# A change to a kernel

A Trainium2 kernel in raw Bass. Each change is traced through the code before it is run; then its result is given, and at the end why.

## The inputs

From the reference program:

~~~python
kernel_name = 'mk_perceiver_d2_seqx_r2_6d8007'
~~~

The reference program's inputs, by name, type and shape:

~~~text
x: float32 [32, 32, 512]
ctx_1024: float32 [32, 257, 512]
L0_xattn_Wq: float32 [512, 512]
L0_xattn_bq: float32 [512]
L0_xattn_Wk: float32 [512, 512]
L0_xattn_bk: float32 [512]
L0_xattn_Wv: float32 [512, 512]
L0_xattn_bv: float32 [512]
L0_attn_ln_gamma: float32 [512]
L0_attn_ln_beta: float32 [512]
L0_attn_w_qkv: float32 [3072, 512]
L0_attn_w_out: float32 [512, 1024]
L0_attn_b_out: float32 [512]
L0_ffn_gate_w: float32 [16, 512]
L0_ffn_gate_bias: float32 [16]
L0_ffn_w1: float32 [16, 256, 512]
L0_ffn_w2: float32 [16, 512, 256]
L0_ffn_w3: float32 [16, 256, 512]
L0_ffn_ws1: float32 [256, 512]
L0_ffn_ws2: float32 [512, 256]
L0_ffn_ws3: float32 [256, 512]
L1_xattn_W_Q: float32 [512, 512]
L1_xattn_b_Q: float32 [512]
L1_xattn_W_K: float32 [512, 512]
L1_xattn_b_K: float32 [512]
L1_xattn_W_V: float32 [512, 512]
L1_xattn_b_V: float32 [512]
L1_xattn_W_O: float32 [512, 512]
L1_xattn_b_O: float32 [512]
L1_attn_wq: float32 [512, 64]
L1_attn_wk: float32 [512, 64]
L1_attn_wv: float32 [512, 64]
L1_attn_fcq_w: float32 [64, 1024]
L1_attn_fcq_b: float32 [1024]
L1_attn_fck_w: float32 [64, 1024]
L1_attn_fck_b: float32 [1024]
L1_attn_fcv_w: float32 [64, 1024]
L1_attn_fcv_b: float32 [1024]
L1_attn_fco_w: float32 [1024, 512]
L1_attn_fco_b: float32 [512]
L1_ffn_w12: float32 [8, 2048, 512]
L1_ffn_w3: float32 [8, 512, 1024]
L1_ffn_gate_w: float32 [8, 512]
~~~

## The kernel

This version passes the check below. Parts that the changes do not touch are left out, as marked.

~~~python
from contextlib import ExitStack
import numpy as np
import concourse.bass as bass
from concourse import mybir
F32 = mybir.dt.float32
F32R = mybir.dt.float32r
U32 = mybir.dt.uint32
ALU = mybir.AluOpType
ACT = mybir.ActivationFunctionType
AX_X = mybir.AxisListType.X
P = 128
B, NQ, D = 32, 32, 512
S = 257
SE = 258
T = B * NQ
NT = T // P
SEQ = P // NQ
DC = D // P
HALF = 512
NHALF = T // HALF
DH = 64
HH = 8
E0, I0, K0 = 16, 256, 4
G0, GK0 = 4, 2
# ... lines 25 to 31 stand in the diff
LN_EPS = 1e-5
F_SIZE, R_SIZE = 74 * 256, 69 * 256
R_CROSS, R_FOLD, F_CROSS = 32 * 256, 37 * 256, 33 * 256
N_SIZE, L_NORM = 3328, 4
class Links:
    def __init__(self, engine, sem):
        self.engine, self.sem, self.done, self.turn, self.k, self.per = engine, sem, 0, 0, 0, 0
    def enter(self, turn, per):
        self.turn, self.per, self.k = turn * per, per, 0
    def leave(self, turns):
        assert self.k == self.per, (self.k, self.per)
        self.done, self.turn, self.k, self.per = self.done + turns * self.per, 0, 0, 0
    def link(self, instruction):
        instruction.then_inc(self.sem, 1)
        self.k += 1
        self.engine.wait_ge(self.sem, self.turn + (self.done + self.k))
        if not self.per:
            self.done, self.k = self.done + 1, 0
class Area:
    def __init__(self, tensor, size, at=0):
        self.tensor, self.size, self.at = tensor, size, at
    def take(self, *shape):
        n = int(np.prod(shape))
        at, self.at = self.at, self.at + n + n % 2
        assert self.at <= self.size, ("arena", self.at, self.size)
        ap = self.tensor[:, at:at + n]
        if len(shape) > 1:
            names = "abcd"[:len(shape)]
            ap = ap.rearrange(f"p ({' '.join(names)}) -> p {' '.join(names)}", **dict(zip(names, shape)))
        return ap
def routed_tiles(layer):
    return ((K0, K1)[layer] * T + (E0, E1)[layer] * (P - 1)) // P
def build(nc, d, out):
    with ExitStack() as ctx:
        def sb(name, shape, dt=F32):
            return ctx.enter_context(nc.sbuf_tensor(name, shape, dt))
        layer_sems = []
        def sem(name):
            layer_sems.append(nc.alloc_semaphore(name=name))
            return layer_sems[-1]
# ... lines 72 to 76 left out
                def _(eng):
                    numbers = sorted(s.num for s in layer_sems)
                    while numbers:
                        n = next((n for n, v in enumerate(numbers) if v != numbers[0] + n), len(numbers))
                        eng.sem_clear(range(numbers[0], numbers[0] + n))
                        numbers = numbers[n:]
# ... lines 83 to 96 left out
        banks = ctx.enter_context(nc.psum_tensor("banks", [P, 8, 512], F32))
        ones, earlier = sb("ones", [P, P], F32R), sb("earlier", [P, P], F32R)
        def mm3(psum, lh, ll, rh, rl, first=True, last=True):
# ... lines 100 to 105 left out
        def row_statistics(eng, sem_added, count, passed, n):
            eng.wait_ge(sem_added, count)
            eng.sem_inc(passed, 1)
            dve.bn_stats(stats[:, n, :], x[:, n, :])
        def layer_norm(tag, affine=None, ahead=None, keep=None):
            f = Area(na, N_SIZE)
            L = 4
            xn = keep or [f.take(D) for _ in range(L)]
# ... lines 114 to 117 left out
            s_xn, s_xa, s_turned, s_hi, s_lo, s_links = (
# ... lines 119 to 133 left out
                def _(eng):
                    if ahead:
                        programs, loads, splits = ahead
                        programs[0](eng, loads)
                @block.gpsimd
                def _(eng):
                    if ahead:
                        programs, loads, splits = ahead
                        programs[2](eng, splits)
# ... lines 143 to 209 left out
                def _(eng):
                    for n in range(NT):
                        wait_normed(eng, n)
                        if n >= L:
                            eng.wait_ge(s_lo, n - L + 1)
                        for c in range(DC):
                            ins = pe.transpose(banks[:, n % L, c * P:(c + 1) * P], xn[n % LX][:, c * P:(c + 1) * P], ident[:])
                        ins.then_inc(s_turned, 1)
        def split_programs(tag, weights, staging):
            s_ld = [sem(f"{tag}_weight{k}") for k in range(len(weights))]
            s_hi = [sem(f"{tag}_high{k}") for k in range(len(weights))]
            s_w = [sem(f"{tag}_split{k}") for k in range(len(weights))]
            slots = len(staging)
# ... lines 223 to 231 left out
            def low(eng, which=range(len(weights))):
                for k in which:
                    hi, lo, _ = weights[k]
# ... lines 235 to 240 left out
        def gain_loads(eng=None):
# ... lines 242 to 247 left out
        def cross_one_head():
# ... lines 249 to 253 left out
            staging = [f.take(DC, D) for _ in range(3)]
# ... lines 255 to 260 left out
            xn = [n_area.take(D) for _ in range(4)]
# ... lines 262 to 274 left out
            s_mom, s_root, s_xn, s_turned, s_hi, s_lo, s_mm, s_out = (
# ... lines 276 to 279 left out
            def load_rows(eng, n, u):
                eng.dma_start(cl[u][0:SEQ, :], d["ctxLast"][bass.ds(SEQ * n, SEQ), :]).then_inc(s_cl[u], 16)
                for j in range(SEQ):
                    eng.dma_start(cn[u][j], d["ctx"][SEQ * n + j, 0:2 * P, :]
                                  .rearrange("(k p) e -> p k e", p=P)).then_inc(s_ctx[u][j], 16)
            jobs = [(h, c) for h in range(NHALF) for c in range(DC)]
            L, MB = 4, 4
# ... lines 287 to 289 left out
            with nc.sbuf_tensor("ra_fold", [P, R_FOLD], F32R) as ra2:
# ... lines 291 to 293 left out
                with nc.Block() as block:
# ... lines 295 to 307 left out
                    def _(eng):
# ... lines 309 to 312 left out
                        pool.affine_select(out=ident[:], in_=ident[:], compare_op=ALU.not_equal, fill=1.0,
                                           base=0, pattern=[[-1, P]], channel_multiplier=1).then_inc(s_id, 1)
# ... lines 315 to 404 left out
                        def turn(n):
                            eng.wait_ge(s_xn, n + 1)
                            if n >= L:
                                eng.wait_ge(s_lo, n - L + 1)
                            for c in range(DC):
                                ins = pe.transpose(banks[:, n % L, c * P:(c + 1) * P], xn[n % L][:, c * P:(c + 1) * P], ident[:])
                            ins.then_inc(s_turned, 1)
# ... lines 412 to 426 left out
            with nc.sbuf_tensor("fa_cross", [P, F_CROSS], F32) as fa2:
# ... lines 428 to 432 left out
                    def _(eng):
                        load_turned(eng, 1, 1)
                        load_rows(eng, 1, 1)
# ... lines 436 to 479 left out
                    def _(eng):
                        gain_loads(eng)
                        with eng.Fori(0, NT // 2 - 1) as i:
                            for u in range(2):
                                n = 2 * i + u
                                eng.wait_ge(s_sc, SEQ * n + 3 * SEQ)
                                load_turned(eng, n + 2, u)
                                eng.wait_ge(s_pv, SEQ * n + 2 * SEQ)
                                load_rows(eng, n + 2, u)
                    @block.gpsimd
                    def _(eng):
                        pool.memset(own, 1.0).then_inc(s_own, 1)
                        eng.wait_ge(s_own, 1)
                        pool.affine_select(out=own, in_=own, compare_op=ALU.is_ge, fill=0.0, base=0,
                                           pattern=[[-NQ, SEQ]], channel_multiplier=1).then_inc(s_own, 1)
                        eng.wait_ge(s_own, 2)
                        pool.affine_select(out=own, in_=own, compare_op=ALU.is_gt, fill=0.0, base=NQ,
                                           pattern=[[NQ, SEQ]], channel_multiplier=-1).then_inc(s_own, 1)
# ... lines 498 to 647 left out
        def self_attention(tag, low_rank):
            scale = float(DH) ** -0.5
            HD = HH * DH
# ... lines 651 to 700 left out
                def _(eng):
                    first_half[1][0](eng)
                    constant_loads(eng)
                @block.gpsimd
                def _(eng):
                    first_half[1][2](eng, (0, 1))
                    constants(eng)
                @block.scalar
                def _(eng):
                    for j, (h, k) in enumerate(jobs):
                        eng.wait_ge(s_mm, j + 1)
                        own = slice(0, DH if k else P)
                        act.activation((rqk, rv)[k][0][own, h * HALF:(h + 1) * HALF], banks[own, j, :],
                                       ACT.Copy).then_inc(s_hi, 1)
                        if j == 0:
                            first_half[1][1](eng, (0, 1))
                @block.vector
                def _(eng):
                    for j, (h, k) in enumerate(jobs):
                        eng.wait_ge(s_hi, j + 1)
                        tok, own = slice(h * HALF, (h + 1) * HALF), slice(0, DH if k else P)
                        dve.tensor_tensor((rqk, rv)[k][1][own, tok], banks[own, j, :],
                                          (rqk, rv)[k][0][own, tok].bitcast(F32), ALU.subtract)
                    wide = ones[DH:P, 0:1].bitcast(F32).to_broadcast([P - DH, T])
                    dve.tensor_copy(rv[0][DH:P, :], wide)
                    dve.tensor_scalar(rv[1][DH:P, :], wide, -1.0, None, ALU.add)
                @block.tensor
                def _(eng):
                    eng.wait_ge(s_w[0], 1)
                    for j, (h, k) in enumerate(jobs):
                        tok = slice(h * HALF, (h + 1) * HALF)
                        for c in range(DC):
                            ins = mm3(banks[:, j, :], w64[0][:, c, k * P:(k + 1) * P], w64[1][:, c, k * P:(k + 1) * P],
                                      xh[:, c, tok], xl[:, c, tok], c == 0, c == DC - 1)
                        ins.then_inc(s_mm, 1)
# ... lines 736 to 771 left out
        def half_of_heads(tag, low_rank, hh, scale, HD, EC, bo, pb, mask, ss, bqc, bkc, rqk, rv, buffers, programs,
# ... lines 773 to 781 left out
            with nc.Block() as block:
                rest = ((2,) if low_rank else (1, 2, 3)) if hh == 0 else None
                @block.sync
                def _(eng):
                    if hh:
                        programs[1][0](eng)
                    elif not low_rank:
                        programs[0](eng, (3,))
                        constant_loads(eng)
                @block.gpsimd
                def _(eng):
                    if hh:
                        programs[1][2](eng)
                    else:
                        if not low_rank:
                            constants(eng)
                        programs[2](eng, rest)
                @block.scalar
                def _(eng):
                    if hh:
                        programs[1][1](eng)
                    else:
                        programs[1](eng, rest)
# ... lines 805 to 816 left out
                def _(eng):
                    for j, (k, e, h) in enumerate(jobs):
                        if j >= NB:
                            eng.wait_ge(s_out, j - NB + 1)
                        cols, tok = slice(e * P, (e + 1) * P), slice(h * HALF, (h + 1) * HALF)
                        eng.wait_ge(s_w[0 if low_rank else k], 1)
                        if low_rank:
                            rows = slice(DH * k, DH * k + DH)
# ... lines 825 to 854 left out
            with nc.Block() as block:
                if hh == 0:
                    @block.sync
                    def _(eng):
                        following[0][0](eng)
                else:
                    @block.sync
                    def _(eng):
                        layer = int(low_rank)
                        for rows in (sorted_rows[layer], y_scratch[layer]):
                            wide = rows.rearrange("(j p) d -> p j d", p=P)
                            eng.dma_start(wide, zeros[:, 0:rows.shape[1]].unsqueeze(1)
                                          .to_broadcast(wide.shape)).then_inc(s_zeroed[layer], 16)
# ... lines 868 to 888 left out
                def _(eng):
# ... lines 890 to 913 left out
                    def blocks(n, u):
                        eng.wait_ge(s_tr, n + 1)
                        for j in range(SEQ):
                            rows = slice(NQ * j, NQ * j + NQ)
# ... lines 918 to 931 left out
                def _(eng):
# ... lines 933 to 960 left out
                    def add(n, u):
# ... lines 962 to 964 left out
                        dve.tensor_tensor(x[:, n, :], banks[:, 4 * u, :], x[:, n, :], ALU.add).then_inc(s_xa, 1)
# ... lines 966 to 981 left out
                def _(eng):
                    eng.sem_inc(s_s, LEAD)
                    eng.sem_inc(s_v, LEAD)
                    eng.sem_inc(s_o, LEAD)
                    def scores(n, u):
                        eng.wait_ge(s_qk, n + 1)
                        eng.sem_inc(s_began, 1)
                        for c in range(EC):
                            for j in range(SEQ):
                                own = slice(NQ * j, NQ * j + NQ)
                                for k in range(2):
                                    rows = slice(DH * k, DH * k + DH)
# ... lines 994 to 1006 left out
                    def p_v(n, u):
                        eng.wait_ge(s_vg, n + 1)
                        eng.wait_ge(s_pb, n + 1)
                        for h in range(HH):
                            rows = slice(DH * (h % 2), DH * (h % 2) + DH)
# ... lines 1012 to 1033 left out
        class Plan:
            def __init__(self, layer):
# ... lines 1036 to 1055 left out
                self.count = f.take(self.routed)
                self.offset = f.take(self.offsets, self.routed)
                E = self.experts
                self.end, self.expert = f.take(E), f.take(E)
                self.tiles, self.before, self.tri, self.ids = f.take(E), f.take(E), f.take(E, E), f.take(E)
# ... lines 1061 to 1066 stand in the diff
                self.sorted = sorted_rows[layer]
            def place(self, n):
                e, q = divmod(n, self.units)
                return (e * self.offsets + q // self.group) % self.groups * self.group * UNIT + q % self.group * UNIT
            def raw(self, n):
                if n < self.preloaded:
                    return self.staging[n], self.s_ld[n], 16
                if n < self.slots:
                    return tails[self.place(n) // UNIT][:, 3 * D:UNIT], self.s_fill[n - self.preloaded], 16
                b, k = (n - self.slots) % self.staged, (n - self.slots) // self.staged
                return self.staging[b], self.s_ld[b], 16 * (k + 1 + (b < self.preloaded))
# ... lines 1078 to 1088 stand in the diff
            tri, tiles, before = plan.tri, plan.tiles, plan.before
            gm, gk = f.take(NT, G0), f.take(NT, G0)
            mx, sm, rank = f.take(NT), f.take(NT), f.take(NT, E)
            first_slot = f.take(NT, E)
# ... lines 1093 to 1098 stand in the diff
            def compare(links, v, n, dst):
                a4, b4 = gt[:, :, 0:n, 0:n], eq[:, :, 0:n, 0:n]
                if n == E:
                    a4, b4 = gt, eq
# ... lines 1103 to 1108 left out
                links.link(dve.tensor_tensor(a4, a4, b4, ALU.add))
                links.link(dve.reduce_sum(dst, a4, AX_X))
            def load_gate(eng, _):
                if layer == 0:
                    eng.dma_start(gbias, d["L0_ffn_gate_bias"].partition_broadcast(P)).then_inc(s_ld, 16)
# ... lines 1114 to 1121 stand in the diff
                    act.activation(gate_high, gate, ACT.Copy).then_inc(s_gate, 1)
            def gate_lows(eng, _):
                pool.memset(gate, 0.0).then_inc(s_clear, 1)
                pool.memset(tri, 1.0).then_inc(s_tri, 1)
                for i in range(plan.offsets):
                    for g in range(plan.groups):
                        e = next(e for e in range(plan.groups) if ((e + plan.first) * plan.offsets + i) % plan.groups == g)
                        pool.memset(plan.rank_offset[:, i, e::plan.groups], float(g * plan.group * UNIT))
                eng.wait_ge(s_tri, 1)
                pool.affine_select(out=tri, in_=tri, compare_op=ALU.is_gt, fill=0.0, base=0,
# ... lines 1132 to 1137 stand in the diff
                eng.wait_ge(s_gate, 1)
                pool.tensor_tensor(gate_low, gate, gate_high.bitcast(F32), ALU.subtract).then_inc(s_gate, 1)
            layer_norm(norm, ahead=((load_gate, gate_highs, gate_lows), (0,), (0,)), keep=plan.xn)
            with nc.Block() as block:
# ... lines 1142 to 1147 stand in the diff
                    act.activation(logits[0:E].rearrange("e (h t) -> e h t", h=NHALF), banks[0:E, 4:4 + NHALF, :],
                                   ACT.Copy).then_inc(s_act, 1)
                    if layer == 0:
# ... lines 1151 to 1157 left out
                def _(eng):
# ... lines 1159 to 1171 left out
                    else:
# ... lines 1173 to 1175 left out
                        dve.tensor_tensor(t1, sel, mx.unsqueeze(2).to_broadcast([P, NT, E]),
                                          ALU.subtract).then_inc(s_in, 1)
                    compare(links, sel, E, rank)
                    dve.tensor_scalar(kept, rank, float(K), None, ALU.is_lt).then_inc(s_kept, 1)
# ... lines 1180 to 1232 left out
        def experts(tag, plan, w, to=None):
            STAGED = plan.staged
            U, R, K, FIRST_TILES = plan.units, plan.slots, plan.choices, plan.shared
            M = U // 2
            E, J = plan.experts, plan.routed
            units = U * plan.ranks
            y_dram = y_scratch[plan.layer]
            tiles = [("shared", t) for t in range(plan.shared)] + [("routed", j) for j in range(plan.routed)]
            TILES = len(tiles)
# ... lines 1242 to 1249 left out
            some, rank, end, nonempty, rank_end = (t.take(E) for _ in range(5))
# ... lines 1251 to 1253 left out
            mine = f.take(2, K)
            gh, gl = ([r.take(DC, P) for _ in range(2)] for _ in range(2))
            s_rows, s_stored = ([sem(f"{tag}_{n}{u}") for u in range(2)] for n in ("rows", "stored"))
            (s_hi, s_split, s_h, s_sg, s_hf, s_ht, s_hh, s_hl, s_y, s_kept, s_added, s_began, s_turned, s_xh, s_xl, s_links) = (
# ... lines 1258 to 1277 stand in the diff
                return tiles[i][0]
            def units_at(n):
                first = 2 * (n - 2) if plan.shared else START + 2 * n
                return [k for k in range(first, first + 2) if START <= k < R]
            def routed_before(i):
                return sum(kind == "routed" for kind, _ in tiles[:i])
            def shared_before(i):
                return sum(kind == "shared" for kind, _ in tiles[:i])
            def y_rows(k, t):
                pool.indirect_dma_start(x[:, t, :], None, y_dram, bass.IndirectOffsetOnAxis(
                    ap=plan.slot.bitcast(U32)[:, k, t:t + 1], axis=0), compute_op=ALU.add).then_inc(s_got[t], 16)
            def wait_stored(eng):
                for u in range(2):
                    eng.wait_ge(s_stored[u], 16 * ((plan.routed + 1 - u) // 2))
            with nc.Block() as block:
# ... lines 1293 to 1299 stand in the diff
                        if n >= R + STAGED:
                            eng.wait_ge(s_split, n - STAGED + 1)
                        elif n >= R and n - R < plan.preloaded:
                            eng.wait_ge(s_split, n - R + 1)
                        plan.load_unit(eng, w, n, e if r < E else E)
                    if to is not None:
                        s_out = sem("x_stored")
                        for half in range(2):
                            own = slice(half * NT // 2, (half + 1) * NT // 2)
                            for t in range(NT)[own]:
                                eng.wait_ge(s_got[t], 16 * K)
                            eng.dma_start(to[:, own, :], x[:, own, :]).then_inc(s_out, 16)
                        eng.wait_ge(s_out, 32)
                @block.gpsimd
                def _(eng):
                    for t in range(NT):
                        for k in range(K):
                            pool.indirect_dma_start(plan.sorted, bass.IndirectOffsetOnAxis(
                                ap=plan.slot.bitcast(U32)[:, k, t:t + 1], axis=0), plan.rows[:, t, :], None).then_inc(plan.s_scattered, 16)
                    eng.wait_ge(s_tables, 2)
                    eng.wait_ge(s_split, R)
                    eng.sem_inc(s_began, 1)
# ... lines 1322 to 1328 stand in the diff
                            eng.wait_ge(s_y, U * FIRST_TILES + q + 1)
                        else:
                            if q == 0 or at is None:
                                at = eng.value_load(plan.end.bitcast(U32)[0:1, e - plan.first:e - plan.first + 1], min_val=0,
                                                    max_val=U * TILES)
                            eng.wait_ge(s_y, at + (q + 1))
                        eng.sem_inc(s_began, 1)
                        pool.tensor_copy(hi, raw).then_inc(s_pair, 1)
                        eng.wait_ge(s_pair, n - R + 1)
                        pool.tensor_tensor(lo, raw, hi.bitcast(F32), ALU.subtract).then_inc(s_split, 1)
                    last = [eng.value_load(plan.stored.bitcast(U32)[0:1, u:u + 1], min_val=16, max_val=16 * J) for u in range(2)]
                    for u in range(2):
                        eng.wait_ge(s_stored[u], last[u])
                        eng.sem_inc(s_began, 1)
                    if plan.shared:
                        eng.wait_ge(s_added, plan.shared)
# ... lines 1345 to 1349 left out
                @block.scalar
                def _(eng):
                    def weights_high(n):
# ... lines 1353 to 1368 stand in the diff
                            eng.wait_ge(s_y, U * i + 2 * U)
                            if j >= 2:
                                eng.wait_ge(s_stored[j % 2], 16 * (j // 2))
                            eng.wait_ge(s_weighed, j + 1)
                            act.activation(ys[j % 2], banks[:, YB + i % 2, :], ACT.Copy,
# ... lines 1374 to 1376 left out
                    def count(i):
# ... lines 1378 to 1381 left out
                    def ready(m, needed):
                        eng.wait_ge(s_split, needed + (2 * m + 2))
                        eng.sem_inc(s_ready, 1)
                    def first_rows():
                        eng.wait_ge(s_tables, 2)
                        eng.wait_ge(plan.s_scattered, 16 * K * NT)
# ... lines 1388 to 1398 stand in the diff
                        for m in range(M):
                            n = M * i + m
                            eng.wait_ge(s_h, n + 1)
                            if n:
                                eng.wait_ge(s_hf, n)
                            act.activation(sg, banks[:, HB + n % 2, :].rearrange("p (u k t) -> p u k t", u=2, k=2)[:, :, 0, :],
                                           ACT.Silu).then_inc(s_sg, 1)
# ... lines 1406 to 1412 stand in the diff
                            if m < M - 1:
                                ready(m + 1, needed)
                            elif i + 1 < TILES:
                                ready(0, ahead)
# ... lines 1417 to 1420 left out
                        needed = ahead
                    keep_y(TILES - 1)
                    wait_stored(eng)
                @block.vector
# ... lines 1425 to 1436 stand in the diff
                        links.link(dve.reduce_sum(rank, pairs, AX_X))
                        links.link(dve.tensor_tensor(pairs, rank.unsqueeze(1).to_broadcast(square),
                                                     plan.ids.unsqueeze(2).to_broadcast(square), ALU.is_equal))
                        links.link(dve.tensor_tensor(pairs, pairs, nonempty.unsqueeze(1).to_broadcast(square), ALU.mult))
# ... lines 1441 to 1444 left out
                        eng.sem_inc(s_tables, 1)
                    def tile_tables(eng):
# ... lines 1447 to 1478 left out
                        eng.sem_inc(s_tables, 1)
                    def weigh_rows(j):
                        eng.wait_ge(s_rows[j % 2], 16 * (j // 2 + 1))
                        if j >= 2:
                            eng.wait_ge(s_weighed, j - 1)
                        row = xt[j % 2]
                        dve.scalar_tensor_tensor(mine[:, j % 2], row[:, D + K:D + 2 * K], plan.number[:, j:j + 1], row[:, D:D + K],
                                                 ALU.is_equal, ALU.mult).then_inc(s_mine, 1)
                        eng.wait_ge(s_mine, j + 1)
                        dve.reduce_sum(plan.slot_weight[:, j:j + 1], mine[:, j % 2], AX_X).then_inc(s_weighed, 1)
                    def rows_low(j):
                        eng.wait_ge(s_xh, j + 1)
                        dve.tensor_tensor(gl[j % 2], chunks(banks[:, XB, :]), gh[j % 2].bitcast(F32),
                                          ALU.subtract).then_inc(s_xl, 1)
                    def add_shared(i):
                        kind, t = tiles[i]
                        if kind == "shared":
                            eng.wait_ge(s_y, U * i + 2 * U)
                            dve.tensor_tensor(x[:, t, :], banks[:, YB + i % 2, :], x[:, t, :], ALU.add).then_inc(s_added, 1)
                    if plan.shared:
                        for n in range(START):
# ... lines 1500 to 1515 stand in the diff
                            up3 = banks[:, HB + n % 2, :].rearrange("p (u k t) -> p u k t", u=2, k=2)[:, :, 1, :]
                            dve.tensor_tensor(hf, up3, sg, ALU.mult).then_inc(s_hf, 1)
                            eng.wait_ge(s_ht, n + 1)
                            if n:
                                eng.wait_ge(s_y, U + 2 * n)
                            turned = banks[:, TB, 0:2 * P].rearrange("p (u t) -> p u t", u=2)
                            dve.tensor_copy(hh_, turned).then_inc(s_hh, 1)
# ... lines 1523 to 1528 stand in the diff
                            for k in units_at(n):
                                weights_low(k)
                            if plan.shared and n == 0:
                                tile_tables(eng)
                    if plan.layer == 0:
                        for t in range(NT):
                            eng.wait_ge(s_got[t], 16 * K)
                            dve.bn_stats(stats[:, t, :], x[:, t, :])
                @block.tensor
                def _(eng):
                    eng.sem_inc(s_y, U)
                    def turn(j):
                        eng.wait_ge(s_rows[j % 2], 16 * (j // 2 + 1))
                        if j:
                            eng.wait_ge(s_xl, j)
# ... lines 1544 to 1549 stand in the diff
                            kind, j = tiles[i]
                            if kind == "shared":
                                self.at = [h % plan.groups * plan.group * UNIT for h in range(plan.offsets)]
                            else:
                                self.at, self.tile = [], j
# ... lines 1555 to 1558 left out
                        def pair(self, m, low, at):
                            base, start = self.at[2 * m // plan.group], 2 * m % plan.group * UNIT
# ... lines 1561 to 1564 left out
                        def part(self, q, low, at, n):
                            base = self.at[q // plan.group]
# ... lines 1567 to 1570 left out
                    def up(i, m, wt, which):
                        kind, j = tiles[i]
                        n = M * i + m
                        if 0 in which:
# ... lines 1575 to 1578 left out
                            eng.wait_ge(s_ready, n + 1)
# ... lines 1580 to 1589 left out
                    def turn_h(n):
                        eng.wait_ge(s_hf, n + 1)
                        if n:
                            eng.wait_ge(s_hl, n)
                        for u in range(2):
                            ins = pe.transpose(banks[:, TB, u * P:(u + 1) * P], hf[:, u, :], ident[:])
                        ins.then_inc(s_ht, 1)
                    def down(i, m, wt):
                        eng.wait_ge(s_hl, M * i + m + 1)
                        if m == 0 and i >= 2:
                            if tiles[i - 2][0] == "routed":
# ... lines 1601 to 1608 left out
                    wts = [Weights(i) for i in range(TILES)]
                    def load_offsets(i, m):
                        if M == 1:
                            if i + 2 < TILES and kind_of(i) == kind_of(i + 2) == "routed":
                                wts[i + 2].load()
# ... lines 1614 to 1623 stand in the diff
                        for m in range(M):
# ... lines 1625 to 1630 stand in the diff
                                if rows:
                                    eng.wait_ge(s_tables, 2)
                                    for k in rows:
                                        wts[i + 1 + k].load()
# ... lines 1635 to 1647 left out
        def cross_heads():
# ... lines 1649 to 1656 left out
            staging = [f.take(DC, D) for _ in range(3)]
# ... lines 1658 to 1671 left out
            with nc.Block() as block:
# ... lines 1673 to 1687 left out
                def _(eng):
# ... lines 1689 to 1693 left out
                    pool.affine_select(out=own, in_=own, compare_op=ALU.is_ge, fill=0.0, base=0,
                                       pattern=[[-XD, 4]], channel_multiplier=1).then_inc(s_own, 1)
                    eng.wait_ge(s_own, 2)
                    pool.affine_select(out=own, in_=own, compare_op=ALU.is_gt, fill=0.0, base=XD,
                                       pattern=[[XD, 4]], channel_multiplier=-1).then_inc(s_own, 1)
# ... lines 1699 to 1702 left out
                def _(eng):
                    high(eng, (1, 2, 3))
# ... lines 1705 to 1719 left out
                def _(eng):
                    eng.wait_ge(s_w[0], 1)
                    for j, job in enumerate(jobs):
# ... lines 1723 to 1731 left out
                        else:
                            e, h = job
                            cols, tok = slice(e * P, (e + 1) * P), slice(h * HALF, (h + 1) * HALF)
# ... lines 1735 to 1758 left out
            with nc.Block() as block:
                @block.sync
                def _(eng):
                    with eng.Fori(0, B // 2 - 1) as i:
                        for u in range(2):
                            n = 2 * i + u + 2
                            eng.wait_ge(s_cl, n + 1)
                            eng.dma_start(stg[u][:, :, 0:S], d["ctxT"][n]).then_inc(s_ld[u], 16)
# ... lines 1767 to 1897 left out
                def _(eng):
                    eng.sem_inc(s_vp, 2)
                    eng.sem_inc(s_y, 1)
                    eng.sem_inc(s_sc, LEAD)
                    eng.sem_inc(s_pv, LEAD)
                    def keys_values(m, u, before=None):
# ... lines 1904 to 1907 left out
                        for e in range(DC):
                            if e >= 2:
                                eng.wait_ge(s_k, DC * m + (e - 1))
                            cols = slice(e * P, (e + 1) * P)
# ... lines 1912 to 1917 left out
                        for k in range(2):
                            eng.wait_ge(s_k, DC * m + (k + 3))
                            for c in range(DC):
                                rows = slice(k * P, (k + 1) * P)
# ... lines 1922 to 1924 left out
                    def scores(m, u):
# ... lines 1926 to 1929 left out
                        eng.sem_inc(s_began, 1)
                        for c in range(DC):
                            out = slice(XD * c, XD * c + XD)
                            for i in range(DC):
                                rows = slice(XD * i, XD * i + XD)
# ... lines 1935 to 1937 left out
                    def turn(g, j, after):
# ... lines 1939 to 1953 left out
                    def p_v(g, j):
# ... lines 1955 to 1958 left out
                        for i in range(DC):
                            for k in range(2):
                                for c in range(DC):
                                    own, cols = slice(XD * c, XD * c + XD), slice(i * P + XD * c, i * P + XD * c + XD)
# ... lines 1963 to 1990 left out
        for part in ("AB", "C", "DE", "F"):
            if not set(part) & set(d.get("stages", "ABCDEF")):
                continue
            with ExitStack() as stack:
                def area(name, shape, dt=F32):
# ... lines 1996 to 2015 stand in the diff
                else:
                    xh, xl = (area(name, [P, DC, T], F32R) for name in ("xh", "xl"))
                    fa, na, zeros = area("fa", [P, F_SIZE]), area("na", [P, N_SIZE]), area("zeros", [P, D + 8])
                    if part == "AB":
                        with nc.sbuf_tensor("ra_cross", [P, R_CROSS], F32R) as ra1:
# ... lines 2021 to 2033 left out
                def _(eng):
                    eng.dma_start(stored, x[:]).then_inc(s_out, 16)
                    eng.wait_ge(s_out, 16)
def layouts(i):
    def t(w):
        return np.swapaxes(w, -1, -2)
    def units(up1, up2, down):
        def up(w):
            return w.reshape(-1, P, DC, P).transpose(0, 3, 2, 1)
# ... lines 2043 to 2089 left out
~~~

## The check

Each version is built for the chip and then run in the instruction-level simulator with its race detector on. The run must end, and the outputs must be finite and agree with the reference within bounds. A version can fail by a data race, a semaphore race, a deadlock, NaN or inf, wrong values, a read of memory that it has not written, or a refusal by the build. The simulator fills memory that was never written with NaN and refuses most reads of bytes that still belong to an earlier tile.

## Change 1, to the kernel above

~~~diff
--- before.py
+++ after.py
@@ -25,7 +25,7 @@
 E1, I1, K1 = 8, 1024, 2
 XH, XD = 16, 32
 UNIT = 6 * D
-REST_R, TEMPS, TEMPS_R = 10 * 256, 43 * 256, 5 * 256
+REST_R = 10 * 256
 LEAD = 2
 FAR = 1e30
 MASKED = -3.4028234663852886e38
@@ -1061,6 +1061,8 @@
                 self.numbers, self.rank_offset = f.take(self.routed), f.take(self.offsets, E + 3)
                 self.small = f.take(64)
                 self.preloaded = self.first * U
+                self.early, self.split_early = U, 0 if self.shared else 4
+                self.lane = f.take(P)
                 self.s_ld = [sem(f"e{layer}_loaded{b}") for b in range(S_)]
                 self.s_fill = [sem(f"e{layer}_filled{n}") for n in range(self.preloaded, self.slots)]
                 self.s_zeroed, self.s_scattered = s_zeroed[layer], gather_sem(f"e{layer}_scattered")
@@ -1078,11 +1080,15 @@
             def load_unit(self, eng, w, n, expert):
                 dst, s_landed, _ = self.raw(n)
                 eng.dma_start(dst, w[expert * self.units + n % self.units]).then_inc(s_landed, 16)
+        def ring(plan, n):
+            at = plan.place(n)
+            return weights[:, at:at + 3 * D], weights[:, at + 3 * D:at + UNIT]
         def routing(tag, plan, norm, w):
             layer, E, K, J = plan.layer, plan.experts, plan.choices, plan.routed
             f, r = Area(temps, TEMPS), Area(temps_r, TEMPS_R)
             gate_high, gate_low, kept = r.take(DC, P), r.take(DC, P), r.take(NT, E)
-            gate, gbias = f.take(DC, P), f.take(E)
+            gate = f.take(DC, P) if plan.shared else plan.staging[0][:, 0:DC * P].rearrange("p (c e) -> p c e", c=DC)
+            gbias = f.take(E)
             logits = f.take(T)
             lg, sc, sel, t1 = (f.take(NT, E) for _ in range(4))
             gt, eq = f.take(NT, E, E), f.take(NT, E, E)
@@ -1093,6 +1099,7 @@
             steps, need = f.take(NT), f.take(E, NT)
             choice_slot, choice_weight = f.take(K, NT, E), f.take(K, NT, E)
             slot = f.take(K, NT)
+            s_early = sem(f"{tag}_early_high")
             s_ld, s_tri, s_clear, s_gate, s_mm, s_act, s_in, s_kept, s_links = (
                 sem(f"{tag}_{n}") for n in ("gate", "earlier", "cleared", "gate_split", "products", "activated", "shifted",
                                             "kept", "links"))
@@ -1114,8 +1121,8 @@
                 eng.wait_ge(s_clear, 1)
                 eng.dma_start(gate[:, :, 0:E], d["L0_ffn_gateT" if layer == 0 else "L1_ffn_gateT"]
                               .rearrange("(c p) e -> p c e", p=P)).then_inc(s_ld, 16)
-                for n in range(plan.first * plan.units):
-                    plan.load_unit(eng, w, n, E)
+                for n in range(plan.early):
+                    plan.load_unit(eng, w, n, E if plan.shared else 0)
             def gate_highs(eng, which):
                 if which:
                     eng.wait_ge(s_ld, 32 if layer == 0 else 16)
@@ -1132,6 +1139,7 @@
                                    pattern=[[1, E], [-1, E]], channel_multiplier=0)
                 exact = dict(allow_small_or_imprecise_dtypes=True)
                 pool.iota(steps, [[P, NT]], base=0, channel_multiplier=0, **exact)
+                pool.iota(plan.lane, [[1, P]], base=0, channel_multiplier=0, **exact)
                 pool.iota(plan.ids, [[1, E]], base=0, channel_multiplier=0, **exact)
                 pool.iota(plan.number, [[P, J]], base=0, channel_multiplier=1, **exact)
                 pool.iota(plan.numbers, [[1, J]], base=0, channel_multiplier=0, **exact).then_inc(s_tri, 1)
@@ -1142,6 +1150,15 @@
                 @block.sync
                 def _(eng):
                     eng.wait_ge(plan.s_zeroed, 32)
+                @block.gpsimd
+                def _(eng):
+                    for n in range(plan.split_early):
+                        hi, lo = ring(plan, n)
+                        raw, s_landed, count = plan.raw(n)
+                        eng.wait_ge(s_landed, count)
+                        pool.tensor_copy(hi, raw).then_inc(s_early, 1)
+                        eng.wait_ge(s_early, n + 1)
+                        pool.tensor_tensor(lo, raw, hi.bitcast(F32), ALU.subtract)
                 @block.scalar
                 def _(eng):
                     eng.wait_ge(s_mm, 1)
@@ -1258,20 +1275,19 @@
                 sem(f"{tag}_{n}") for n in ("w_high", "w_split", "h_products", "silu", "h", "h_turned", "h_high", "h_low", "y",
                                             "y_kept", "y_added", "began", "turned", "x_high", "x_low", "pool_links"))
             START = U if plan.shared else 6
-            s_ready = sem(f"{tag}_weights_ready")
+            EARLY = plan.split_early
+            one_hot = plan.staging[0][:, 0:NT * P].rearrange("p (t s) -> p t s", t=NT)
+            s_ready, s_hot = sem(f"{tag}_weights_ready"), sem(f"{tag}_one_hot")
             s_pair, s_tables, s_table_links = (sem(f"{tag}_{n}") for n in ("pool_high", "tables", "table_links"))
             HB, YB, XB, TB = 0, 2, 4, 6
             s_got = [gather_sem(f"{tag}_y_rows{t}") for t in range(NT)]
             s_mine, s_weighed = sem(f"{tag}_slot_weights"), sem(f"{tag}_slots_weighed")
-            def ring(n):
-                at = plan.place(n)
-                return weights[:, at:at + 3 * D], weights[:, at + 3 * D:at + UNIT]
             def rows_at(i, m):
                 ahead = i + 2 if M == 1 else i + 1
                 first = M == 1 and i + 1 < TILES and kind_of(i) == "shared" and kind_of(i + 1) == "routed"
                 if first:
                     return [0, 1]
-                if m != (0 if M == 1 else 1) or ahead >= TILES or tiles[ahead][0] != "routed":
+                if m != (0 if M == 1 else 1 if i else M - 1) or ahead >= TILES or tiles[ahead][0] != "routed":
                     return []
                 return [tiles[ahead][1]] if M > 1 or kind_of(i) == "routed" else []
             def kind_of(i):
@@ -1293,7 +1309,9 @@
                 @block.sync
                 def _(eng):
                     eng.wait_ge(s_tables, 1)
-                    for n in range(plan.preloaded, units):
+                    for n in range(plan.early, units):
+                        if n == R and not plan.shared:
+                            eng.wait_ge(s_turned, 1)
                         r = n // U - plan.first
                         if n % U == 0 and r < E:
                             e = eng.value_load(plan.expert.bitcast(U32)[0:1, r:r + 1], min_val=0, max_val=E - 1)
@@ -1322,7 +1340,7 @@
                     at = None
                     for n in range(R, units):
                         e, q = divmod(n - R, U)
-                        hi, lo = ring(n)
+                        hi, lo = ring(plan, n)
                         raw, s_landed, count = plan.raw(n)
                         eng.wait_ge(s_landed, count)
                         if plan.shared and e == 0:
@@ -1353,16 +1371,18 @@
                         if n < R:
                             raw, s_landed, count = plan.raw(n)
                             eng.wait_ge(s_landed, count)
-                            act.activation(ring(n)[0], raw, ACT.Copy).then_inc(s_hi, 1)
+                            act.activation(ring(plan, n)[0], raw, ACT.Copy).then_inc(s_hi, 1)
                     def load_rows(j):
                         eng.dma_start(xt[j % 2], plan.sorted[j * P:(j + 1) * P, :]).then_inc(s_rows[j % 2], 16)
                     def rows_high(j):
                         if j < plan.routed:
                             eng.wait_ge(s_turned, j + 1)
                             act.activation(gh[j % 2], chunks(banks[:, XB, :]), ACT.Copy).then_inc(s_xh, 1)
-                            if j + 2 < plan.routed:
-                                eng.wait_ge(s_weighed, j + 1)
-                                load_rows(j + 2)
+                            following = [j + 2] if plan.shared or j > 1 else [2, 3] if j else []
+                            for k in following:
+                                if k < plan.routed:
+                                    eng.wait_ge(s_weighed, k - 1)
+                                    load_rows(k)
                     def keep_y(i):
                         kind, j = tiles[i]
                         if kind == "routed":
@@ -1388,11 +1408,11 @@
                         load_rows(0)
                         load_rows(1)
                     act.activation(table[:, 0:1], epst[:], ACT.Silu)
-                    for n in range(START):
+                    for n in range(EARLY, START):
                         weights_high(n)
                     if not plan.shared:
-                        first_rows()
                         rows_high(0)
+                        eng.wait_ge(s_tables, 2)
                     needed = count(0)
                     ready(0, needed)
                     for i, (kind, j) in enumerate(tiles):
@@ -1406,7 +1426,7 @@
                             for k in units_at(n):
                                 weights_high(k)
                             rows = rows_at(i, m)
-                            if plan.shared and 0 in rows:
+                            if plan.shared and 0 in rows or not plan.shared and n == 1:
                                 first_rows()
                             if m == 0 and i + 1 < TILES:
                                 ahead = count(i + 1)
@@ -1425,12 +1445,16 @@
                 def _(eng):
                     def weights_low(n):
                         if n < R:
-                            eng.wait_ge(s_hi, n + 1)
-                            hi, lo = ring(n)
+                            eng.wait_ge(s_hi, n + 1 - EARLY)
+                            hi, lo = ring(plan, n)
                             dve.tensor_tensor(lo, plan.raw(n)[0], hi.bitcast(F32), ALU.subtract).then_inc(s_split, 1)
                     links = Links(eng, s_table_links)
+                    if EARLY:
+                        eng.sem_inc(s_split, EARLY)
                     def expert_tables(eng):
                         links.link(dve.tensor_scalar(nonempty, plan.tiles, 0.0, None, ALU.is_gt))
+                        if not plan.shared:
+                            links.link(dve.memset(nonempty[:, 0:1], 1.0))
                         square = [P, E, E]
                         links.link(dve.tensor_tensor(pairs, nonempty.unsqueeze(1).to_broadcast(square), plan.tri, ALU.mult))
                         dve.tensor_tensor(end, plan.before, plan.tiles, ALU.add)
@@ -1500,16 +1524,26 @@
                             weights_low(n)
                     expert_tables(eng)
                     if not plan.shared:
+                        for k in range(K):
+                            for t in range(NT):
+                                if k == 0:
+                                    ins = dve.tensor_scalar(one_hot[:, t, :], plan.lane, plan.own_slot[:, k, t:t + 1], None,
+                                                            ALU.is_equal)
+                                else:
+                                    ins = dve.scalar_tensor_tensor(one_hot[:, t, :], plan.lane, plan.own_slot[:, k, t:t + 1],
+                                                                   one_hot[:, t, :], ALU.is_equal, ALU.add)
+                            links.link(ins)
+                        eng.sem_inc(s_hot, 1)
                         tile_tables(eng)
-                        for n in range(START):
+                        rows_low(0)
+                        for n in range(EARLY, START):
                             weights_low(n)
-                        weigh_rows(0)
-                        rows_low(0)
                     for i, (kind, j) in enumerate(tiles):
                         for m in range(M):
                             n = M * i + m
-                            for k in rows_at(i, m):
-                                weigh_rows(k)
+                            if plan.shared or i:
+                                for k in rows_at(i, m):
+                                    weigh_rows(k)
                             eng.wait_ge(s_sg, n + 1)
                             if n:
                                 eng.wait_ge(s_ht, n)
@@ -1523,6 +1557,9 @@
                             eng.wait_ge(s_hh, n + 1)
                             dve.tensor_tensor(hl, turned, hh_.bitcast(F32), ALU.subtract).then_inc(s_hl, 1)
                             for k in rows_at(i, m):
+                                if not plan.shared and not i:
+                                    weigh_rows(0)
+                                    weigh_rows(1)
                                 rows_low(k)
                             if m == 0 and i:
                                 add_shared(i - 1)
@@ -1544,6 +1581,14 @@
                         for c in range(DC):
                             cols = slice(c * P, (c + 1) * P)
                             ins = pe.transpose(banks[:, XB, cols], xt[j % 2][:, cols], ident[:])
+                        ins.then_inc(s_turned, 1)
+                    def pick_first():
+                        eng.wait_ge(s_hot, 1)
+                        for c in range(DC):
+                            cols = slice(c * P, (c + 1) * P)
+                            for t in range(NT):
+                                ins = pe.matmul(banks[:, XB, cols], plan.xn[t][:, cols], one_hot[:, t, :], start=t == 0,
+                                                stop=t == NT - 1)
                         ins.then_inc(s_turned, 1)
                     class Weights:
                         def __init__(self, i):
@@ -1614,10 +1659,10 @@
                         elif m and i + 1 < TILES and m - 1 < plan.offsets:
                             wts[i + 1].load()
                     if not plan.shared:
+                        pick_first()
                         eng.wait_ge(s_tables, 2)
                         for _ in range(plan.offsets):
                             wts[0].load()
-                        turn(0)
                     up(0, 0, wts[0], range(DC))
                     for i, (kind, j) in enumerate(tiles):
                         wt = wts[i]
@@ -1625,6 +1670,12 @@
                             n = M * i + m
                             rows = rows_at(i, m)
                             after = (i, m + 1) if m < M - 1 else (i + 1, 0)
+                            if not plan.shared and n == M - 1:
+                                turn_h(n)
+                                down(i, m, wt)
+                                turn(1)
+                                up(1, 0, wts[1], range(DC))
+                                continue
                             if i + 1 < TILES and kind_of(i) != kind_of(i + 1):
                                 turn_h(n)
                                 down(i, m, wt)
@@ -1996,20 +2047,25 @@
                     return stack.enter_context(nc.sbuf_tensor(f"{name}_{part}", shape, dt))
                 if part in ("C", "F"):
                     REST = (48, 35)[part == "F"] * 256
-                    tails = None
                     rest, rest_r = area("rest", [P, REST]), area("rest_r", [P, REST_R], F32R)
                     plan = Plan(0 if part == "C" else 1)
                     na = plan.small
                     w = d["L0_units" if part == "C" else "L1_units"]
+                    if part == "C":
+                        xh, xl = (area(name, [P, DC, T], F32R) for name in ("xh", "xl"))
+                    with nc.sbuf_tensor(f"weights_{part}", [P, plan.slots * UNIT], F32R) as weights:
+                        pass
+                    kept_early = 0 if part == "C" else plan.early
+                    tails = [area(f"tail{n}", [P, UNIT]) for n in range(kept_early)]
+                    TEMPS, TEMPS_R = ((43 * 256, 5 * 256), (2960, 1088))[part == "F"]
                     with ExitStack() as opening:
-                        xh, xl = ((stack if part == "C" else opening).enter_context(
-                            nc.sbuf_tensor(f"{name}_{part}", [P, DC, T], F32R)) for name in ("xh", "xl"))
+                        if part == "F":
+                            xh, xl = (opening.enter_context(nc.sbuf_tensor(f"{name}_{part}", [P, DC, T], F32R))
+                                      for name in ("xh", "xl"))
                         temps = opening.enter_context(nc.sbuf_tensor(f"temps_{part}", [P, TEMPS], F32))
                         temps_r = opening.enter_context(nc.sbuf_tensor(f"temps_r_{part}", [P, TEMPS_R], F32R))
                         routing("ra" if part == "C" else "rb", plan, "nc" if part == "C" else "nf", w)
-                    with nc.sbuf_tensor(f"weights_{part}", [P, plan.slots * UNIT], F32R) as weights:
-                        pass
-                    tails = [area(f"tail{n}", [P, UNIT]) for n in range(plan.slots)]
+                    tails += [area(f"tail{n}", [P, UNIT]) for n in range(kept_early, plan.slots)]
                     experts("ea" if part == "C" else "eb", plan, w, None if part == "C" else stored)
                     if part == "C":
                         free_semaphores()
~~~

### Trace

1. The diff, in order.
 - `TEMPS`, `TEMPS_R` leave the constants. They become 11008 and 1280 for C, 2960 and 1088 for F.
 - `Plan` gains `early = U`, `split_early` (0 or 4) and `lane` (128 columns).
 - `ring` moves out to `build`. In layer 1 `gate` becomes a view of `staging[0]`.
 - `s_early` is new. `load_gate` loads `plan.early` units. A lane iota is added. A Pool program splits units 0 to 3 in routing's second block.
 - In `experts`: `one_hot` in `staging[0]`, `s_hot`, `rows_at` moved to m=3 for tile 0, and a sync wait on `s_turned` at n=R.
 - ACT: new row prefetch, `weights_high` from EARLY, `first_rows` at n=1. DVE: shifted `s_hi` counts, `s_split` credit, nonempty[0]=1, one-hot build, late `weigh_rows`.
 - PE: `pick_first` replaces `turn(0)`, with a special branch at n=M-1. Allocation: `weights` and 8 tails are placed before the temporaries in F.

2. Shapes. Layer 1 has I=1024, so U=8, M=4, E=8, K=2, and no shared tile; `first` is 0. J=(2048+1016)//128=23. Layer 0 has U=2, and `early`=2 equals the old `first*units` with one shared expert, so layer 0 keeps its loads.

3. Does `temps` in F hold the takes? gbias 8, logits 1024, four of 64 = 256, gt and eq 1024, gm and gk 64, mx/sm/rank 80, first_slot 64, steps and need 72, the choice pair 256, slot 16: 2864, below 2960. `temps_r`: 512+512+64=1088, exactly the size.

4. SBUF in F while routing runs: x 16384, ident/ones/earlier 1536, rest 35840, rest_r 10240, eight tails 98304, xh and xl 32768, temps 11840, temps_r 4352: 211264 bytes. The usable size is about 212992. The experts phase with 12 slots (the count that would fit; its line is left out) is 16384+1536+35840+10240+147456=211456. The opening is 192 bytes below a phase that already fits. The small tensors are common to both.

5. Do tails still alias `weights`? `weights` is entered and left directly before tail0, so both start at one address. Tails 0 to 7 stay while temporaries stack above them. After `opening` closes, the later tails follow tail 7. With 12 slots, group 4 and offsets 2, `place(0..7)` gives 0..7 units, so `raw(n)` indexes only existing tails. These three values are inferred, since their lines are left out.

6. Early DMA: `load_unit(eng, w, n, 0)` for n=0..7 writes the low half of each tail and raises `s_fill[n]`. xh, xl and temps do not overlap it. Pool waits `s_landed`, copies to hi, waits `s_early` n+1, then subtracts into lo in place, the same bytes elementwise as before. The block end separates this from PE's reads. Whether that block already had a Pool program is in left-out lines.

7. Counts. ACT's first `weights_high` is n=4 and makes `s_hi`=1; DVE waits n+1-4=1. DVE adds 4 to `s_split` before its first low, so after n=4 it is 5 and after n=11 it is 12. Pool's wait for R is met. `ready(0, 0)` needs 2, given by the credit. Sync starts at n=8, where n%8==0 and r=1, so `e` is loaded before its first use.

8. Does expert 0 match unit set 0? `memset(nonempty[:, 0:1], 1.0)` is linked before `pairs`, so rank 0 is expert 0 even when it has no tile, and the hard-coded expert in the early loads agrees. An empty expert 0 has its end at 0.

9. One-hot: 8 writes for k=0, a link on the last, then 8 accumulating writes, a link, and then `s_hot`. DVE is a FIFO and the linked wait covers the reads by k=1. Size 1024 of 1536 columns. `gate` used the same bytes in earlier blocks. Staging is loaded from n=R; sync waits `s_turned` 1, raised by the last picking matmul, and PE's matmuls complete in order. That closes the overwrite question.

10. `pick_first`: out[feature, slot] = sum over tokens of xn[token, feature]*one_hot[token, slot], which is the transposed layout that `turn` gave. Four column groups in bank XB run one after another. The Trainium skill's PSUM page says `first_mm` clears bits and not data, so finished groups survive. Empty slots give 0, like the zeroed rows. `plan.own_slot` is not defined in a printed line; rows carry slot numbers at D+K, which suits such a name.

11. Start-up order. ACT: highs 4 and 5, `rows_high(0)` waits `s_turned` 1. PE waits `s_hot`. DVE sends `s_hot` before any wait on ACT, builds the tables, then `rows_low(0)` waits `s_xh` 1. No cycle. ACT then waits `s_tables` 2, which DVE raises before `rows_low(0)`.

12. Tile 0. ACT at n=1 waits the scatter, started by Pool with no dependency on tiles, and loads rows 0 and 1. At n=3, PE does `turn_h(3)`, `down`, then `turn(1)`, which needs `s_rows[1]` 16 and `s_xl` 1. DVE produces `s_hl` 4 before `weigh_rows(0)`, `weigh_rows(1)` and `rows_low(1)`. ACT's `rows_high(1)` gets `s_turned` 2, then `s_weighed` 1 and 2 for rows 2 and 3. xt[1] is overwritten only after turn 1 and weigh 1; xt[0] after weigh 0, with no PE reader left. `up(1,0)` needs readiness 5: `units_at` ended at units 10 and 11 with n=2, so `s_split` 10 is available.

13. Does `continue` skip an offset load? `load_offsets` acts at m-1 < offsets; with offsets 2 that is m=1 and m=2, both in the ordinary branch. Only offsets of 3 or more would lose one.

14. Tile 1, m=1: `weigh_rows(2)` needs `s_rows[0]` 32, met by the load above. `rows_high(2)` then loads row 4 after `s_weighed` 3; row 3 is not loaded twice. The sequence then matches the old one to j=22, where loads stop at `routed`.

15. The lane's 128 extra columns in `rest` (8960) cannot be summed: most takes are left out. An overrun would be an arena assert at build. This and the unseen `own_slot` are the residual risks.

16. Weighing: no fault follows from printed lines. The riskiest access is the reuse of `staging[0]` by `one_hot`, closed by `eng.wait_ge(s_turned, 1)` at n == R. The forecast is a pass, with a build refusal next.

Verdict before the run: it passes the check (chance of passing: 77 in 100).

### Result

The version passed the check. It also gave the right result on a Trainium2 chip.

## Why change 1 passed

A near version failed with a semaphore race:

~~~text
SemaphoreRace: DVE (I-20351) increments semaphore 184:eb_w_split from 5 to 6 and is not ordered after Activation (I-19175)'s wait for it >= 2, which can be met by Pool (I-18592) (incremented it to 4) and also by this update: on hardware the wait may pass after either.
~~~

From that version to this one:

~~~diff
--- before.py
+++ after.py
@@ -1335,6 +1335,4 @@
                             pool.indirect_dma_start(plan.sorted, bass.IndirectOffsetOnAxis(
                                 ap=plan.slot.bitcast(U32)[:, k, t:t + 1], axis=0), plan.rows[:, t, :], None).then_inc(plan.s_scattered, 16)
-                    if EARLY:
-                        eng.sem_inc(s_split, EARLY)
                     eng.wait_ge(s_tables, 2)
                     eng.wait_ge(s_split, R)
@@ -1452,4 +1450,6 @@
                             dve.tensor_tensor(lo, plan.raw(n)[0], hi.bitcast(F32), ALU.subtract).then_inc(s_split, 1)
                     links = Links(eng, s_table_links)
+                    if EARLY:
+                        eng.sem_inc(s_split, EARLY)
                     def expert_tables(eng):
                         links.link(dve.tensor_scalar(nonempty, plan.tiles, 0.0, None, ALU.is_gt))
@@ -1542,8 +1542,7 @@
                         for m in range(M):
                             n = M * i + m
-                            for k in rows_at(i, m):
-                                if k == 1 and not plan.shared:
-                                    weigh_rows(0)
-                                weigh_rows(k)
+                            if plan.shared or i:
+                                for k in rows_at(i, m):
+                                    weigh_rows(k)
                             eng.wait_ge(s_sg, n + 1)
                             if n:
@@ -1559,4 +1558,7 @@
                             dve.tensor_tensor(hl, turned, hh_.bitcast(F32), ALU.subtract).then_inc(s_hl, 1)
                             for k in rows_at(i, m):
+                                if not plan.shared and not i:
+                                    weigh_rows(0)
+                                    weigh_rows(1)
                                 rows_low(k)
                             if m == 0 and i:
@@ -1669,4 +1671,10 @@
                             rows = rows_at(i, m)
                             after = (i, m + 1) if m < M - 1 else (i + 1, 0)
+                            if not plan.shared and n == M - 1:
+                                turn_h(n)
+                                down(i, m, wt)
+                                turn(1)
+                                up(1, 0, wts[1], range(DC))
+                                continue
                             if i + 1 < TILES and kind_of(i) != kind_of(i + 1):
                                 turn_h(n)
~~~

The easiest place to break was the credit for the four units that are split early. In the passing version the vector program runs `eng.sem_inc(s_split, EARLY)` before any `weights_low`. Both the credit and the later increments up to `R` come from one program, in order. The scalar engine's first `ready` wait, for at least 2, is therefore always met by the credit of 4. Pool adds to `s_split` only after `eng.wait_ge(s_split, R)`, so its own increments cannot meet that early wait.

The near version issued the same credit from Pool, after the scatters, and nothing ordered it with the vector engine's increments. The message shows Pool reaching 4 and a vector increment from 5 to 6. That increment is the vector engine's second, likely the one for unit 5. Without Pool's credit, two vector increments alone would make 2, so different increments could meet one wait.

The rule that decides this comes from the message: an update that could also meet a wait must be ordered after it, or after the updates that the wait counted. In the near version a late credit would only make the count too low, and the early units were split in an earlier block. Harm on a chip there looks unlikely, but that version was not run on one.

The trace in hindsight. The forecast was right. Step 7 came closest to the deciding place: it counted the credit ("DVE adds 4 to `s_split` before its first low", with the count going to 5 and then 12). It never asked which engine may issue the credit, or whether other increments could meet the wait for 2. Step 16 named `one_hot` over `staging[0]` as the riskiest access; its line does hold, but the near run failed elsewhere.

Step 5 (12 slots, group 4, offsets 2), step 7 (`count(0)` as 0), step 10 (`plan.own_slot`) and step 13 rested on left-out lines or inference. The message's wait for at least 2 supports `count(0)` as 0. The pass settles the two doubts of step 15: the arena holds `lane`, and `own_slot` exists with fitting values.

To carry over. When a change credits a counting semaphore for work done earlier, check that the other increments that could meet the same wait are ordered after the credit or after that wait, for instance by issuing the credit first in the program that makes them.
